# A change to a kernel

A Trainium2 kernel in raw Bass. Each change is traced through the code before it is run; then its result is given, and at the end why.

## The inputs

From the reference program:

~~~python
kernel_name = 'mk_flamingo_gated_d4_seqx_r4_6bbbd5'
~~~

The reference program's inputs, by name, type and shape:

~~~text
x: float32 [8, 256, 256]
ctx_1024: float32 [8, 77, 256]
mask_BxSxS2_bf1: bool [8, 256, 77]
g_xattn: float32 [4]
g_ffn: float32 [4]
L0_xattn_Wq: float32 [256, 256]
L0_xattn_bq: float32 [256]
L0_xattn_Wk: float32 [256, 256]
L0_xattn_bk: float32 [256]
L0_xattn_Wv: float32 [256, 256]
L0_xattn_bv: float32 [256]
L0_xattn_Wo: float32 [256, 256]
L0_xattn_bo: float32 [256]
L0_ffn_router_w: float32 [256, 8]
L0_ffn_router_b: float32 [8]
L0_ffn_sw1: float32 [256, 512]
L0_ffn_sb1: float32 [512]
L0_ffn_sw2: float32 [512, 256]
L0_ffn_sb2: float32 [256]
L0_ffn_rw1: float32 [8, 256, 512]
L0_ffn_rb1: float32 [8, 512]
L0_ffn_rw2: float32 [8, 512, 256]
L0_ffn_rb2: float32 [8, 256]
L1_xattn_Wq: float32 [256, 1024]
L1_xattn_Wkv: float32 [256, 2048]
L1_xattn_Wo: float32 [1024, 256]
L1_xattn_null_kv: float32 [2, 64]
L1_xattn_q_scale: float32 [64]
L1_xattn_k_scale: float32 [64]
L1_xattn_ln_in_g: float32 [256]
L1_xattn_ln_in_b: float32 [256]
L1_xattn_ln_ctx_g: float32 [256]
L1_xattn_ln_ctx_b: float32 [256]
L1_xattn_ln_out_g: float32 [256]
L1_xattn_ln_out_b: float32 [256]
L1_ffn_Wr: float32 [256, 8]
L1_ffn_br: float32 [8]
L1_ffn_W1: float32 [8, 256, 1024]
L1_ffn_b1: float32 [8, 1024]
L1_ffn_W2: float32 [8, 1024, 256]
L1_ffn_b2: float32 [8, 256]
L2_xattn_Wq: float32 [256, 1024]
L2_xattn_bq: float32 [1024]
L2_xattn_Wk: float32 [256, 1024]
L2_xattn_bk: float32 [1024]
L2_xattn_Wv: float32 [256, 1024]
L2_xattn_bv: float32 [1024]
L2_xattn_Wo: float32 [1024, 256]
L2_xattn_bo: float32 [256]
L2_ffn_gate_W: float32 [8, 256]
L2_ffn_gate_b: float32 [8]
L2_ffn_wi_W: float32 [1024, 256]
L2_ffn_wi_b: float32 [1024]
L2_ffn_wo_W: float32 [256, 1024]
L2_ffn_wo_b: float32 [256]
L2_ffn_lora_A: float32 [8, 4, 256]
L2_ffn_lora_B: float32 [8, 1024, 4]
L3_xattn_Wq: float32 [256, 256]
L3_xattn_bq: float32 [256]
L3_xattn_Wk: float32 [256, 256]
L3_xattn_bk: float32 [256]
L3_xattn_Wv: float32 [256, 256]
L3_xattn_bv: float32 [256]
L3_xattn_Wo: float32 [256, 256]
L3_xattn_bo: float32 [256]
L3_ffn_gate_w: float32 [8, 256]
L3_ffn_gate_bias: float32 [8]
L3_ffn_w1: float32 [8, 256, 256]
L3_ffn_w3: float32 [8, 256, 256]
L3_ffn_w2: float32 [8, 256, 256]
L3_ffn_sw1: float32 [512, 256]
L3_ffn_sw3: float32 [512, 256]
L3_ffn_sw2: float32 [256, 512]
~~~

## The kernel

This version passes the check below. Parts that the changes do not touch are left out, as marked.

~~~python
from contextlib import ExitStack
import concourse.bass as bass
import numpy as np
from concourse import mybir
F32 = mybir.dt.float32
F32R = mybir.dt.float32r
U8 = mybir.dt.uint8
I32 = mybir.dt.int32
ACT = mybir.ActivationFunctionType
ALU = mybir.AluOpType
AX = mybir.AxisListType
P = 128
NBATCH = 8
SEQ = 256
D = 256
DC = D // P
TOKENS = NBATCH * SEQ
TILES = TOKENS // P
TPB = SEQ // P
# ... lines 20 to 28 left out
BLOCK = 256
BLOCKS = (2 * TOKENS + 8 * (BLOCK - 1)) // BLOCK
# ... lines 31 to 57 left out
class Step:
    def __init__(self, engine, sem, per=0, base=0):
        self.engine, self.t = engine, Tally(sem, per, base)
    def round(self, i):
        self.t.round(i)
    def did(self, ins):
        self.t.add(ins)
    def then(self, ins):
        self.t.add(ins)
        self.engine.wait_ge(self.t.sem, self.t.value())
# ... lines 68 to 71 left out
def build(nc, dram, out, stages):
    with ExitStack() as whole:
# ... lines 74 to 81 left out
        def resident(name, shape, dt=F32):
            return whole.enter_context(nc.sbuf_tensor(name, shape, dt))
        psum = whole.enter_context(nc.psum_tensor("psum", [P, 8, BANK], F32))
# ... lines 85 to 93 left out
        stats = resident("stats", [P, TILES, 6])
        mv = resident("mv", [P, TILES, 2])
        var = resident("var", [P, TILES])
# ... lines 97 to 103 stand in the diff
        homes.update(rows_room(nc, stages))
# ... lines 105 to 114 stand in the diff
        attentions, expert_layers = stages[0::2], stages[1::2]
        assert all(kind == "a" for kind, n in attentions) and all(kind == "f" for kind, n in expert_layers)
        for (_, a), (_, f), following in zip(attentions, expert_layers, [n for kind, n in attentions[1:]] + [None]):
# ... lines 118 to 133 left out
def own_follows(n):
    return n + 1 < len(ATTN) and ATTN[n + 1]["l2norm"]
def shared_room(nc, stages):
    homes = {}
    for kind, n in stages:
# ... lines 139 to 160 left out
        for rows in takes:
# ... lines 162 to 165 left out
def rows_room(nc, stages):
    homes = {}
    for kind, n in stages:
        cfg = (ATTN if kind == "a" else FFN)[n]
        with ExitStack() as room:
            homes[cfg["name"], "xT"] = room.enter_context(nc.sbuf_tensor(f"{cfg['name']}_xT_home", [P, DC, TOKENS], F32))
    return homes
def query_weights(env, n):
    inner, w = HEADS * ATTN[n]["hd"], env["context_w"]
    names = ["wq"] + (["wqr"] if ATTN[n]["rope"] else [])
    first = 3 if ATTN[n]["hd"] == 16 else 1
    return {k: w[:, (first + j) * DC * inner:(first + j + 1) * DC * inner].rearrange("p (c i) -> p c i", c=DC)
            for j, k in enumerate(names)}
def rows_part(env, n, sb, xn, depth, bank, stated):
# ... lines 180 to 182 left out
    name, own = cfg["name"], cfg["l2norm"]
    xT = env["homes"][name, "xT"]
    banks, places = depth
    sems = {k: env["sem"](f"{name}r_{k}") for k in (
        "loaded", "chain", "var_done", "rstd_done", "once", "stats2", "x_normed", "x_turned", "x_out")}
# ... lines 188 to 195 left out
        step = Step(dve, sems["chain"], base=k)
# ... lines 197 to 201 left out
    def power(pool, k, tiles):
# ... lines 203 to 246 left out
    def turned_out(act, b):
# ... lines 248 to 271 left out
def context_part(env, n, sb, work, weights_loaded, rows):
    cfg = ATTN[n]
    nc, dram, psum, ident = env["nc"], env["dram"], env["psum"], env["ident"]
# ... lines 275 to 278 left out
    own, rope = cfg["l2norm"], cfg["rope"]
# ... lines 280 to 285 left out
    if own:
# ... lines 287 to 300 left out
        source = ctxnT
    else:
# ... lines 303 to 305 left out
        source = env["ctxT"]
# ... lines 307 to 320 left out
    sems = {k: env["sem"](f"{name}c_{k}") for k in (
        "early_in", "loaded", "null_in", "weights_in", "late_in", "chain", "cleared", "k_ready", "k_out", "v_ready", "v_out",
        "shaped", "bias_scaled", "cstats", "cvar_done", "crstd_done", "ctxn_done", "ctx_turned", "ctx_out", "squares",
        "squared", "inverted", "k_normed", "kn_turned", "kn_out")}
# ... lines 325 to 546 left out
    def values_out(dve, j):
# ... lines 548 to 553 left out
        if hd == 16:
            for odd in range(2):
                pairs = lambda v: v.rearrange("p (h o d) -> p h o d", o=2, d=hd)[:, :, odd, :]
# ... lines 557 to 565 left out
        step = Step(dve, sems["chain"])
# ... lines 567 to 573 left out
        step = Step(dve, sems["chain"])
# ... lines 575 to 588 left out
        step = Step(dve, sems["chain"])
# ... lines 590 to 622 left out
    return dict(own=own, load_early=load_early, load=load, load_late=load_late, normalise_start=normalise_start,
# ... lines 624 to 627 left out
                between=hd == 64 and not own, value_parts=len(v_list), rows=rows)
def emit_statistics(nc, dve, source, into, stats_done, var_done, rows=P, tiles=TILES, ready=False):
# ... lines 630 to 640 left out
def front_part(env, pair, n):
# ... lines 642 to 649 left out
    def sb(nm, shape, dt=F32):
        return pair.enter_context(nc.sbuf_tensor(f"{name}_{nm}", shape, dt))
# ... lines 652 to 661 left out
    else:
# ... lines 663 to 665 left out
        HC = UNIT // P
# ... lines 667 to 675 left out
    row = env["context_w"][:, spare_words:spare_words + D] if NB not in (0, E) else None
    if row is not None:
        loads += [(row[:], dram[f"{name}_b2"][NB - 1].partition_broadcast(P))]
    if routed and cfg["shared"]:
        HC = UNIT // P // (2 if cfg["act"] == "silu" else 1)
# ... lines 681 to 688 left out
    sems = {k: env["sem"](f"{name}f_{k}") for k in (
        "loaded", "stored", "chain", "var_done", "rstd_done", "normed", "row_gated", "row_added", "turned", "staged",
        "routed", "logits_out")}
    step = {}
# ... lines 693 to 701 left out
                sems["stored"], 16)
        sp.wait_ge(sems["loaded"], 16 * len(loads))
        if routed:
            sp.wait_ge(sems["stored"], 16 * NBATCH)
    def variance(dve, b):
        chain = step.setdefault("chain", Step(dve, sems["chain"]))
# ... lines 708 to 714 left out
    def power(pool, b):
# ... lines 716 to 743 left out
    def turned_out(act, b, bank):
# ... lines 745 to 770 left out
    f.update(load=load, store=store, variance=variance, power=power, normalise=normalise, turn=turn,
             turned_out=turned_out, route=route, logits_out=logits_out, turned_left=sems["staged"],
             logits_left=sems["logits_out"], gate_row=gate_row if row is not None else None, add_row=add_row)
    return f
def ffn_layer(env, scope, n, following, front):
    cfg = FFN[n]
    nc = env["nc"]
    def sb(name, shape, dt=F32):
        return scope.enter_context(nc.sbuf_tensor(f"{cfg['name']}_{name}", shape, dt))
    routed = cfg.get("routed", False)
    t = dict(front=front, last=following is None)
# ... lines 782 to 788 stand in the diff
        t["xh"], t["xl"] = (env["homes"][cfg["name"], k] for k in ("xh", "xl"))
        t["u3"] = sb("u3", [96, TOKENS], F32R)
    t["work"] = {"ctxnT": sb("spare", [P, DC * NBATCH * CTX])} if following is not None and own_follows(n) else {}
# ... lines 792 to 796 left out
        rows = rows_part(env, following, tables, *t["rows_places"](ATTN[following]), t["stated"])
    ahead = t["ahead"] = None if following is None else context_part(env, following, tables, t["work"], False, rows)
    with nc.Block() as block:
        @block.sync
        def _(sp):
            r_sync(sp)
# ... lines 803 to 810 stand in the diff
            e_gpsimd(pool)
            if ahead:
                t["operands_left"](pool)
# ... lines 814 to 834 left out
class Choice:
    def __init__(self, env, n, sb, sems, logits):
        nc, E = env["nc"], FFN[n]["experts"]
        self.nc, self.sems, self.logits, self.rank = nc, sems, logits, env["rank"]
# ... lines 839 to 846 left out
            self.sems["shifted"], 1)
    def exponentials(self, act):
        act.wait_ge(self.sems["shifted"], 1)
        self.nc.scalar.activation(self.b[:], self.a[:], ACT.Exp).then_inc(self.sems["exped"], 1)
# ... lines 851 to 853 left out
        dve.wait_ge(self.sems["exped"], 1)
# ... lines 855 to 867 left out
def find_rows(env, scope, n, t):
    cfg = FFN[n]
    nc, dram, psum, tg = env["nc"], env["dram"], env["psum"], env["tg"]
    before, ones, counting, marks, codes = (env[k] for k in ("before", "ones", "counting", "marks", "codes"))
    name, E = cfg["name"], cfg["experts"]
    gate = tg[:, 4 + n:5 + n]
    gates, logits, rb = t["gates"], t["front"]["logits"], t["front"]["rb"]
# ... lines 875 to 881 stand in the diff
    m2 = choose.m2
    thresholds, up_to = sb("thresholds", [P, E, 8]), sb("up_to", [P, E, E])
# ... lines 884 to 888 left out
    expert_f, rows_f = sb("expert_f", [P, BLOCKS]), sb("rows_f", [P, 2, TILES])
    consts = [(thresholds[:], dram["thresholds"]), (up_to[:], dram["up_to"]), (block_index[:], dram["block_index"])]
    low_row = sb("low_row", [P, 2 * TILES])
    reached, sums = sb("reached", [P, 2 * TILES]), sb("sums", [P, MARKS])
    source, wrapped = sb("source", [P, 2 * BLOCKS]), sb("wrapped", [P, 2 * BLOCKS])
# ... lines 894 to 900 stand in the diff
    def choose_two(dve, step):
# ... lines 902 to 911 left out
        nc.vector.tensor_tensor(oh1[:], oh1[:], oh2[:], ALU.add).then_inc(sems["chosen"], 1)
        dve.wait_ge(sems["chosen"], 1)
# ... lines 914 to 916 left out
            dve.wait_ge(sems["exped"], 1)
# ... lines 918 to 925 left out
    def place_rows(dve, step):
        pairs, wide = [P, TILES, E], [P, E, E]
        dve.wait_ge(sems["counted"], 1)
# ... lines 929 to 936 left out
        dve.wait_ge(sems["consts"], 16 * len(consts))
# ... lines 938 to 948 left out
        first = totals
        step.then(nc.vector.tensor_tensor(first[:], oh1[:], oh2[:], ALU.subtract))
# ... lines 951 to 957 stand in the diff
        nc.vector.tensor_scalar(t["block_expert"][:], expert_f[:], float(E - 1), None, ALU.min).then_inc(
            sems["blocks_done"], 1)
        t["beside"](dve, "rows")
        return first, have
    def invert_rows(dve, step):
        wide = [P, 2 * TILES, MARKS]
        rows = rows_f[:].rearrange("p k t -> p (k t)")
# ... lines 965 to 969 left out
            sems["coded"], 1)
        t["beside"](dve, "reached")
        dve.wait_ge(sems["chain"], step.t.value())
        for q in range(4):
# ... lines 974 to 976 left out
            nc.vector.tensor_tensor(same_row[:, some, :], low_row[:, some].unsqueeze(2).to_broadcast([P, 8, P]),
                                    counting[:, 0:P].unsqueeze(1).to_broadcast([P, 8, P]), ALU.is_equal).then_inc(
                                        sems["same"], 1)
        t["beside"](dve, "same")
    def decode_rows(dve, step):
# ... lines 982 to 990 stand in the diff
        first, spare = place_rows(dve, step)
# ... lines 992 to 999 left out
        pe.wait_ge(sems["chosen"], 1)
# ... lines 1001 to 1003 left out
                         stop=True).then_inc(sems["counted"], 1)
    def sum_codes(pe):
        pe.wait_ge(sems["coded"], 1)
        for j in range(2 * TILES):
            if j % 8 == 0:
                pe.wait_ge(sems["same"], j // 8 + 1)
            last = nc.tensor.matmul(psum[:, 7, 0:MARKS], same_row[:, j, :], at_least[:, j, :], start=(j == 0),
                                    stop=(j == 2 * TILES - 1))
        last.then_inc(sems["summed"], 1)
    t.update(count_chosen=count_chosen, sum_codes=sum_codes)
    return sync, vector
def choose_low_rank(env, scope, n, t):
# ... lines 1016 to 1018 left out
    def sb(nm, shape, dt=F32):
        return scope.enter_context(nc.sbuf_tensor(f"{name}_{nm}_sb", shape, dt))
    sems = {k: env["sem"](f"{name}_{k}") for k in ("chain", "shifted", "exped", "masked")}
    choose = Choice(env, n, sb, sems, t["front"]["logits"])
    um = t["um"] = sb("um", [P, TILES, 96])
    t.update(exponentials=choose.exponentials, masked=sems["masked"])
# ... lines 1025 to 1027 left out
        step = Step(dve, sems["chain"])
# ... lines 1029 to 1038 left out
def experts(env, scope, n, t):
    cfg = FFN[n]
    nc, dram, psum, x, ident, front = env["nc"], env["dram"], env["psum"], env["x"], env["ident"], t["front"]
    name, U = cfg["name"], cfg["units"]
    HC = UNIT // P
    xT, xh, xl, u3 = front["xT"], t["xh"], t["xl"], t["u3"]
    gate = env["tg"][:, 4 + n:5 + n]
    def sb(nm, shape, dt=F32):
        return scope.enter_context(nc.sbuf_tensor(f"{name}_{nm}_sb", shape, dt))
# ... lines 1048 to 1058 left out
    sems = {k: env["sem"](f"{name}x_{k}") for k in (
        "bias_in", "lora_in", "x_high", "x_low", "w1_high", "w1_low", "w2_high", "w2_low", "lora_high", "lora_low",
        "u_turned", "u_high", "u_low", "hidden", "product", "activated", "lowered", "added", "stated")}
# ... lines 1062 to 1083 left out
    def tensor(pe):
# ... lines 1085 to 1092 left out
        def first(u, c):
# ... lines 1094 to 1164 left out
    def vector(dve):
        def low(out, whole, part, sem):
            nc.vector.tensor_tensor(out, whole, part.bitcast(F32), ALU.subtract).then_inc(sems[sem], 1)
# ... lines 1168 to 1177 left out
        def first(u, c):
# ... lines 1179 to 1209 left out
    def operands_left(engine):
        engine.wait_ge(sems["product"], 4 * U * CHUNKS + PROD0)
    def banks_left(pe):
        pe.wait_ge(sems["activated"], HC * U * CHUNKS + HC)
        pe.wait_ge(sems["added"], 4 * U * CHUNKS + ADD0)
    def stated(dve, tiles):
        dve.wait_ge(sems["stated"], tiles)
# ... lines 1217 to 1223 stand in the diff
        act.sem_inc(sems["activated"], HC)
    def vector_credits(dve):
        dve.sem_inc(sems["lowered"], LOW0)
        dve.sem_inc(sems["added"], ADD0)
    return sync, gpsimd, tensor, scalar, vector, (tensor_credits, scalar_credits, vector_credits)
# ... lines 1229 to 1235 stand in the diff
    HC = HB // 2 if silu else HB
    func = {"gelu": ACT.Gelu, "relu": ACT.Relu, "silu": ACT.Silu}[cfg["act"]]
    shared = cfg["shared"]
    FIRST = (NBATCH // 2 + (shared == 1)) if shared else 0
# ... lines 1240 to 1252 stand in the diff
        return scope.enter_context(nc.sbuf_tensor(f"{name}_{nm}_sb", shape, dt))
    w1 = [sb(f"w1_{k}", [P, DC, UNIT]) for k in range(DEPTH * per_expert)]
    w2 = [sb(f"w2_{k}", [P, HC, D]) for k in range(DEPTH * per_expert)]
# ... lines 1256 to 1258 left out
    xT_all = t["front"]["xT"]
    PER_UNIT = 32
# ... lines 1261 to 1273 stand in the diff
        free = [w1[2][:].rearrange("p c i -> p (c i)"), w1[3][:].rearrange("p c i -> p (c i)"),
                w2[1][:].rearrange("p h d -> p (h d)"), w2[2][:].rearrange("p h d -> p (h d)")]
        return (lambda tile: free[tile // 4][:, tile % 4 * D:(tile % 4 + 1) * D]), (1, None), lambda b: psum[:, 7, :]
    def stated(dve, tiles):
        dve.wait_ge(sems["stated"], tiles)
    def batch_tiles(b):
        return slice(b * TPB, (b + 1) * TPB)
# ... lines 1281 to 1285 left out
    sems = {k: env["sem"](f"{name}x_{k}") for k in (
        ["stated", "output_stored", *(f"row_in{s}" for s in range(DEPTH)), "turned", "turned_out", "hidden_out", "multiplied", "result_out",
         "combined", "silu_out", "rows_in0", "hid_ready", "w1_high", "w1_low", "w2_high", "w2_low",
         "block_low", "rounded", "lowered", "rows_in1", "stored0", "stored1"]
        + [f"{kind}_in{k}" for k in range(DEPTH * per_expert) for kind in "wb"] + [f"gathered{k}" for k in range(RING)])}
    OUT = 1 if silu else HB
    MULTIPLIED0, HIDDEN0, RESULT0, STORED0, READY0 = 2, 2 * OUT, 1, 16, 2 * HB
    hid_ready = sems["hid_ready"]
    U0, R0 = len(HEAD) * shared, len(HEAD)
    hid_ps = lambda k: psum[:, 2 * k:2 * k + 2, :].rearrange("p b (m s) -> p (b m) s", s=BLOCK)
    y_ps = [psum[:, 4 + q, 0:D] for q in range(BT)]
# ... lines 1297 to 1305 stand in the diff
            body(b, b // DEPTH, b % DEPTH, BLOCKS - 1 - b)
    def begins(b):
# ... lines 1308 to 1315 left out
    def earlier(b, i, s):
        return (b - 1, i, s - 1) if s else (b - 1, i - 1, DEPTH - 1)
    def uses(i, s):
# ... lines 1319 to 1325 stand in the diff
            engine.wait_ge(sems[f"row_in{s}"], i * 16 + 16)
            last = nc.vector.tensor_tensor(result[s % 2][:], psum[:, 4:4 + BT, 0:D],
                                           b2_row[s][:].unsqueeze(1).to_broadcast([P, BT, D]), ALU.add)
        last.then_inc(sems["result_out"], 1)
# ... lines 1330 to 1336 stand in the diff
            units = [expert * per_expert + u for u in range(per_expert)]
            for u, unit in enumerate(units):
                k = s * per_expert + u
# ... lines 1340 to 1345 stand in the diff
            expert, units = what
            if b2_row:
                sp.dma_start(b2_row[s][:], dram[f"{name}_b2"][bass.ds(expert, 1), :].to_broadcast([P, D])).then_inc(
                    sems[f"row_in{s}"], 16)
            for u, unit in enumerate(units if not silu else []):
                k = s * per_expert + u
                sp.dma_start(b1[k][:], dram[f"{name}_b1"][:, bass.ds(unit, 1), :]).then_inc(sems[f"b_in{k}"], 16)
        sp.wait_ge(t["blocks_done"], 1)
        for b in range(DEPTH):
            biases(weights(b, b, False), b)
        sp.wait_ge(sems["turned"], 1)
        if t["ahead"]:
# ... lines 1358 to 1369 stand in the diff
            if shared:
                sp.wait_ge(sems["result_out"], R0 + BLOCKS + max(0, b + 1 - len(HEAD)) + RESULT0)
            sp.dma_start(env["out"][b].rearrange("(h p) d -> p h d", p=P), x[:, batch_tiles(b), :]).then_inc(
                sems["output_stored"], 16)
        sp.wait_ge(sems["output_stored"], 16 * NBATCH)
    t["store_output"] = store_output
    def gpsimd(pool):
# ... lines 1377 to 1383 stand in the diff
                column = t["token_of"][:, b * BT + h:b * BT + h + 1]
# ... lines 1385 to 1404 stand in the diff
            for m in range(HB):
# ... lines 1406 to 1409 left out
        def result_products(r, terms, begin, end):
            if begin:
                pe.wait_ge(sems["result_out"], r + RESULT0)
# ... lines 1413 to 1416 left out
                                            stop=(end and j == len(parts) - 1))
# ... lines 1418 to 1424 stand in the diff
                                               block_rows[s % 2][:, h, c * P:(c + 1) * P], ident[:])
            last.then_inc(sems["turned"], 1)
        def first(b, i, s, u):
# ... lines 1428 to 1430 left out
            if u == 0:
                pe.wait_ge(sems["block_low"], b + 1 + 2)
# ... lines 1433 to 1456 left out
        def body(b, i, s, ahead):
            for u in range(per_expert):
                if u + 1 < per_expert:
                    first(b, i, s, u + 1)
                elif ahead:
                    first(b + 1, *later(i, s, 1), 0)
                if u == per_expert - 1 and ahead >= 2:
                    turn(b + 2, *later(i, s, 2))
                second(b, i, s, u)
# ... lines 1466 to 1476 left out
        shared_blocks(TAIL, U0 + BLOCKS * per_expert, R0 + BLOCKS)
    def scalar(act):
# ... lines 1479 to 1485 stand in the diff
            nc.scalar.activation(hidden_h[q][:], hidden[q][:], ACT.Copy).then_inc(sems["rounded"], 1)
        def activate(v, q, bias):
            if silu:
                act.wait_ge(hid_ready, v * HB + (HC + READY0))
                nc.scalar.activation(silus[q][:], hid_ps(q)[:, 0:HC, :], func).then_inc(sems["silu_out"], 1)
# ... lines 1491 to 1500 left out
        def body(b, i, s, ahead):
            for u in range(per_expert):
                k, v = s * per_expert + u, b * per_expert + u
                if not silu:
                    act.wait_ge(sems[f"b_in{k}"], i * 16 + 16)
                activate(v + U0, k % 2, None if silu else b1[k])
                if u == 0 and not begins(b) and ahead >= 1:
                    take(b + 1, (s + 1) % 2)
                if silu:
                    round_hidden(v + U0, k % 2)
                if follows(ahead, u, 2):
                    round_, k2 = unit_later(i, s, u, 2)
                    act.wait_ge(sems[f"w_in{k2}"], round_ * PER_UNIT + PER_UNIT)
                    act.wait_ge(hid_ready, (v + U0) * HB + (HB + READY0))
                    nc.scalar.activation(w1h[k % 2][:], w1[k2][:], ACT.Copy).then_inc(sems["w1_high"], 1)
                if u == 0 and RESULT_ON_ACT and not begins(b):
                    take_result(act, *earlier(b, i, s))
                if W2_HIGH_ON_ACT and not (begins(b) and u == 0) and follows(ahead, u, 1):
                    round_, k1 = unit_later(i, s, u, 1)
                    act.wait_ge(sems["multiplied"], v + (U0 + MULTIPLIED0))
                    nc.scalar.activation(w2h[(k + 1) % 2][:], w2[k1][:], ACT.Copy).then_inc(sems["w2_high"], 1)
# ... lines 1522 to 1535 left out
    def gated(dve, v, q):
        dve.wait_ge(sems["silu_out"], v + 1)
        dve.wait_ge(hid_ready, v * HB + (HB + READY0))
        dve.wait_ge(sems["multiplied"], v + (MULTIPLIED0 - 1))
        nc.vector.tensor_tensor(hidden[q][:], silus[q][:], hid_ps(q)[:, HC:HB, :], ALU.mult).then_inc(
            sems["hidden_out"], 1)
    def shared_result(dve, b, v0):
        dve.wait_ge(sems["multiplied"], v0 + shared + MULTIPLIED0)
        where = slice(b * BT, (b + 1) * BT)
        nc.vector.scalar_tensor_tensor(x[:, where, :], psum[:, 4:4 + BT, 0:D], gate, x[:, where, :],
                                       ALU.mult, ALU.add).then_inc(sems["result_out"], 1)
# ... lines 1547 to 1570 left out
    def vector(dve):
        def shared_block(b, v0):
            for u in range(shared if silu else 0):
                gated(dve, v0 + u, (v0 + u) % 2)
            shared_result(dve, b, v0)
        def low(out, whole, part, sem):
# ... lines 1577 to 1583 stand in the diff
                if silu:
                    gated(dve, v + U0, q)
                    if not begins(b) and ahead >= 1:
                        split_block(b + 1, (s + 1) % 2)
                    dve.wait_ge(sems["rounded"], v + 1)
                else:
                    dve.wait_ge(sems["hidden_out"], v * OUT + (U0 * OUT + OUT + HIDDEN0))
                    nc.vector.tensor_copy(hidden_h[q][:], hidden[q][:]).then_inc(sems["rounded"], 1)
                    dve.wait_ge(sems["rounded"], v + 1)
                low(hidden_l[q], hidden[q], hidden_h[q], "lowered")
                if u == 0 and not silu and not begins(b) and ahead >= 1:
                    split_block(b + 1, (s + 1) % 2)
                if follows(ahead, u, 2):
                    dve.wait_ge(sems["w1_high"], v + 3)
                    low(w1l[q], w1[unit_later(i, s, u, 2)[1]], w1h[q], "w1_low")
                if u == 0 and not RESULT_ON_ACT and not begins(b):
                    take_result(dve, *earlier(b, i, s))
                if follows(ahead, u, 1):
                    raw = w2[unit_later(i, s, u, 1)[1]]
                    if not W2_HIGH_ON_ACT and not (begins(b) and u == 0):
                        round_, k1 = unit_later(i, s, u, 1)
                        dve.wait_ge(sems[f"w_in{k1}"], round_ * PER_UNIT + PER_UNIT)
                        dve.wait_ge(sems["multiplied"], v + (U0 + MULTIPLIED0))
                        nc.vector.tensor_copy(w2h[1 - q][:], raw[:]).then_inc(sems["w2_high"], 1)
                    dve.wait_ge(sems["w2_high"], v + 2)
# ... lines 1609 to 1620 stand in the diff
            gated(dve, 6, 0)
            shared_result(dve, 2, 4)
# ... lines 1623 to 1637 left out
        if not RESULT_ON_ACT:
            take_result(dve, BLOCKS - 1, (BLOCKS - 1) // DEPTH, (BLOCKS - 1) % DEPTH)
# ... lines 1640 to 1646 stand in the diff
            until = 2 * TILES if k + 1 == len(TAIL) else COMBINED[k]
            for j in range(combined, until):
                combine(j)
            combined = until
        ahead = t["ahead"] if t["ahead"] and t["ahead"]["between"] else None
# ... lines 1652 to 1656 left out
                ahead["rows"]["variance"](dve, j // 4 - 1, batch_tiles(j // 4 - 1))
            if ahead and j >= 8 and j % 4 == 0:
                ahead["rows"]["normalise"](dve, j // 4 - 2, j // 4 - 2)
        if not t["last"]:
            dve.wait_ge(sems["combined"], 2 * TILES)
            nc.vector.bn_stats(env["stats"][:, TILES - 1, :], x[:, TILES - 1, :]).then_inc(sems["stated"], 1)
        if ahead:
            ahead["rows"]["variance"](dve, NBATCH - 1, batch_tiles(NBATCH - 1))
# ... lines 1665 to 1667 left out
    def operands_left(engine):
        engine.wait_ge(sems["multiplied"], UNITS + MULTIPLIED0)
# ... lines 1670 to 1677 stand in the diff
    def scalar_credits(act):
        act.sem_inc(sems["hidden_out"], HIDDEN0)
        act.sem_inc(sems["turned_out"], 2)
    def vector_credits(dve):
        dve.sem_inc(sems["result_out"], RESULT0)
        dve.sem_inc(sems["block_low"], 2)
    return sync, gpsimd, tensor, scalar, vector, (tensor_credits, scalar_credits, vector_credits)
def attention_layer(env, scope, n, front):
# ... lines 1686 to 1691 left out
    def sb(nm, shape, dt=F32):
        return scope.enter_context(nc.sbuf_tensor(f"{name}_{nm}_sb", shape, dt))
# ... lines 1694 to 1701 left out
def first_rows_and_keys(env, scope, n):
    nc, dram, psum, x, g_all = env["nc"], env["dram"], env["psum"], env["x"], env["g_all"]
    name = ATTN[n]["name"]
    half_way = NBATCH // 2
    def sb(name_, shape, dt=F32):
        return scope.enter_context(nc.sbuf_tensor(f"{name}_{name_}", shape, dt))
    sems = {k: env["sem"](f"{name}s_{k}") for k in ("stated", "tables_in", "iota_made", "iota_out", "chain", "ctx_in", "wk_in", "wv_in", "ident_in", "rank_in",
                                                    "gates_in", "made", "tanhed")}
    x_in = [env["sem"](f"{name}s_x_in{b}") for b in range(NBATCH)]
    before, ones, counting, marks, codes = (env[k] for k in ("before", "ones", "counting", "marks", "codes"))
    position = sb("position", [P, 1])
    xn = sb("xn", [P, TILES, D])
    rows = rows_part(env, n, sb, lambda tile: xn[:, tile, :], (2, None), lambda b: psum[:, b % 2, :],
                     lambda dve, tiles: dve.wait_ge(sems["stated"], tiles))
    here = context_part(env, n, sb, {}, True, rows)
    weights = context_weights(env, n)
    batch_tiles = lambda b: slice(b * TPB, (b + 1) * TPB)
    with nc.Block() as block:
# ... lines 1720 to 1732 left out
            sp.dma_start(before[:], dram["before"]).then_inc(sems["tables_in"], 16)
# ... lines 1734 to 1743 left out
                rows["power"](pool, b, batch_tiles(b))
# ... lines 1745 to 1774 left out
        def _(dve):
            here["key_scales"](dve)
            for b in range(NBATCH + 1):
                if b < NBATCH:
                    dve.wait_ge(x_in[b], 16)
                    for tile in range(b * TPB, (b + 1) * TPB):
                        nc.vector.bn_stats(env["stats"][:, tile, :], x[:, tile, :]).then_inc(sems["stated"], 1)
# ... lines 1782 to 1785 left out
                here["values_out"](dve, j)
            step = Step(dve, sems["chain"])
# ... lines 1788 to 1793 stand in the diff
    cfg = ATTN[n]
    nc, dram, psum, x, ident, tg = env["nc"], env["dram"], env["psum"], env["x"], env["ident"], env["tg"]
    name, hd, keys, inner, NC = cfg["name"], cfg["hd"], cfg["keys"], t["inner"], t["NC"]
    xT, keysT, values = t["xT"], t["keysT"], t["values"]
    rope, own, mask = cfg["rope"], cfg["l2norm"], cfg["mask"]
    small = hd == 16
    gate = tg[:, n:n + 1]
    HALF = HEADS // 2
# ... lines 1802 to 1807 left out
    def sb(nm, shape, dt=F32):
        return scope.enter_context(nc.sbuf_tensor(f"{name}_{nm}_sb", shape, dt))
# ... lines 1810 to 1812 left out
    shifted = None if own else [sb(f"shifted{i}", [P, HALF, keys]) for i in range(2)]
# ... lines 1814 to 1848 left out
    sems = {k: env["sem"](f"{name}l_{k}") for k in (
        "loaded", "made", "q_ready", "q_out", "q_done", "sq_ready", "sq_copied", "sq_turned", "sq_out", "q_inverted",
        "scored", "s_free", "chain", "shift", "exped", "probs", "turned", "pt_out", "multiplied", "att_out",
        "y_ready", "y_out", "inv_spread", "inv_out", "topped", "row_added", "gated_row", "wo_in", "stats", "var_done", "rstd_done", "applied", "gained", "added")}
# ... lines 1853 to 1895 left out
    uses = []
# ... lines 1897 to 2451 left out
~~~

## The check

Each version is built for the chip and then run in the instruction-level simulator with its race detector on. The run must end, and the outputs must be finite and agree with the reference within bounds. A version can fail by a data race, a semaphore race, a deadlock, NaN or inf, wrong values, a read of memory that it has not written, or a refusal by the build. The simulator fills memory that was never written with NaN and refuses most reads of bytes that still belong to an earlier tile.

## Change 1, to the kernel above

~~~diff
--- before.py
+++ after.py
@@ -97,7 +97,7 @@
         rstd = resident("rstd", [P, TILES])
         before, ones = resident("before", [P, P]), resident("ones", [P, P])
         counting, marks = resident("counting", [P, P + 1]), resident("marks", [P, MARKS])
-        codes = resident("codes", [P, 2 * TILES])
+        codes, pads = resident("codes", [P, 2 * TILES]), resident("pads", [P, 2 * BLOCKS])
         context_w = resident("context_w", [P, 4 * DC * D * 2])
         homes = shared_room(nc, stages)
         resident("arena", [P, ARENA])
@@ -105,10 +105,11 @@
         resident("rows_room", [P, DC * TOKENS])
         env = dict(nc=nc, context_w=context_w, homes=homes, dram=dram, sem=sem, psum=psum, x=x, ident=ident, half=half, zero=zero, half32=half32, ctxT=ctxT, tg=tg,
                    rank=rank, stats=stats, mv=mv, var=var, rstd=rstd, before=before, ones=ones, counting=counting,
-                   marks=marks, codes=codes)
+                   marks=marks, codes=codes, pads=pads)
         if any(kind == "f" and FFN[n].get("routed") for kind, n in stages):
             env["normed_x"] = nc.dram_tensor("normed_x", (TOKENS, D), F32, kind="Internal").ap()
             env["sorted_y"] = nc.dram_tensor("sorted_y", (BLOCKS * BLOCK, D), F32, kind="Internal").ap()
+            env["slots"] = nc.dram_tensor("slots", (2 * TOKENS + BLOCKS * BLOCK, D), F32, kind="Internal").ap()
         env["context_ready"] = False
         env["out"] = out
         env["g_all"] = g_all
@@ -782,7 +783,7 @@
     if routed:
         t["xn_all"] = front["xn_all"]
         t["gates"] = sb("gates", [P, TILES, cfg["experts"]])
-        t["rows"] = sb("rows", [P, 2 * TILES], I32)
+        t["rows"] = sb("rows", [P, 2 * TILES], I32) if own_follows(n) else None
         t["chosen_gates"] = sb("chosen_gates", [P, 2, TILES])
         t["block_expert"] = sb("block_expert", [P, BLOCKS], I32)
     else:
@@ -803,8 +804,10 @@
             e_sync(sp)
             if ahead:
                 t["operands_left"](sp)
+                t["slots_left"](sp)
                 ahead["load_late"](sp)
             else:
+                t["slots_left"](sp)
                 t["store_output"](sp)
         @block.gpsimd
         def _(pool):
@@ -875,7 +878,7 @@
     def sb(nm, shape, dt=F32):
         return scope.enter_context(nc.sbuf_tensor(f"{name}_{nm}_sb", shape, dt))
     sems = {k: env["sem"](f"{name}_{k}") for k in (
-        "consts", "chain", "shifted", "exped", "coded", "same", "summed", "table_done", "chosen", "counted",
+        "consts", "chain", "shifted", "exped", "coded", "same", "summed", "table_done", "slots_done", "chosen", "counted",
         "rows_done", "blocks_done")}
     choose = Choice(env, n, sb, sems, logits)
     a, b, c, oh1, oh2 = choose.a, choose.b, choose.c, choose.oh1, choose.oh2
@@ -894,7 +897,10 @@
     at_least = env["homes"][name, "at_least"]
     same_row = t["xn_all"][:].rearrange("p t d -> p (t d)").rearrange("p (j r) -> p j r", r=P)
     t["token_of"] = sb("token_of", [P, 2 * BLOCKS], I32)
-    t.update({k: sems[k] for k in ("rows_done", "blocks_done", "table_done")}, exponentials=choose.exponentials)
+    direct = t["direct"] = not own_follows(n)
+    if direct:
+        t["slot_of"], unfilled = sb("slot_of", [P, 2 * BLOCKS], I32), sb("unfilled", [P, 2 * BLOCKS])
+    t.update({k: sems[k] for k in ("rows_done", "blocks_done", "table_done", "slots_done")}, exponentials=choose.exponentials)
     def sync(sp):
         for dst, src in consts:
             sp.dma_start(dst, src).then_inc(sems["consts"], 16)
@@ -951,7 +957,8 @@
         for k, choice in enumerate((first, oh2)):
             step.then(nc.vector.tensor_tensor(have[:], other[:], choice[:], ALU.mult))
             step.then(nc.vector.tensor_reduce(rows_f[:, k, :], have[:], AX.X, ALU.add))
-        nc.vector.tensor_copy(t["rows"][:], rows_f[:].rearrange("p k t -> p (k t)")).then_inc(sems["rows_done"], 1)
+        if not direct:
+            nc.vector.tensor_copy(t["rows"][:], rows_f[:].rearrange("p k t -> p (k t)")).then_inc(sems["rows_done"], 1)
         step.then(nc.vector.tensor_tensor(past[:], block_index[:], ends[:].unsqueeze(1).to_broadcast([P, BLOCKS, E]),
                                           ALU.is_ge))
         step.then(nc.vector.tensor_reduce(expert_f[:], past[:], AX.X, ALU.add))
@@ -982,9 +989,14 @@
         dve.wait_ge(sems["summed"], 1)
         step.then(nc.vector.tensor_copy(sums[:], psum[:, 7, 0:MARKS]))
         step.then(nc.vector.tensor_tensor(source[:], sums[:, 0:MARKS - 1], sums[:, 1:MARKS], ALU.subtract))
+        if direct:
+            step.did(nc.vector.tensor_scalar(unfilled[:], source[:], 0.0, None, ALU.is_equal))
         step.then(nc.vector.tensor_scalar(source[:], source[:], -1.0, 0.0, ALU.add, ALU.max))
         step.then(nc.vector.tensor_scalar(wrapped[:], source[:], float(TOKENS), -float(TOKENS), ALU.is_ge, ALU.mult))
         nc.vector.tensor_tensor(t["token_of"][:], source[:], wrapped[:], ALU.add).then_inc(sems["table_done"], 1)
+        if direct:
+            step.then(nc.vector.tensor_tensor(unfilled[:], unfilled[:], env["pads"][:], ALU.mult))
+            nc.vector.tensor_tensor(t["slot_of"][:], source[:], unfilled[:], ALU.add).then_inc(sems["slots_done"], 1)
     def vector(dve):
         step = Step(dve, sems["chain"])
         choose_two(dve, step)
@@ -1217,7 +1229,8 @@
     def rows_places(attention):
         ring = h32[:].rearrange("p h s -> p (h s)")
         return (lambda tile: ring[:, tile % 8 * D:(tile % 8 + 1) * D]), (2, 4), lambda b: psum[:, b % 2, :]
-    t.update(operands_left=operands_left, banks_left=banks_left, stated=stated, rows_places=rows_places)
+    t.update(operands_left=operands_left, banks_left=banks_left, stated=stated, rows_places=rows_places,
+             slots_left=lambda sp: None)
     def tensor_credits(pe):
         pe.sem_inc(sems["product"], PROD0)
     def scalar_credits(act):
@@ -1229,7 +1242,7 @@
 def routed_experts(env, scope, n, t):
     cfg = FFN[n]
     nc, dram, psum, x, ident = env["nc"], env["dram"], env["psum"], env["x"], env["ident"]
-    xs, ys = env["normed_x"], env["sorted_y"]
+    xs, ys, slots = env["normed_x"], env["sorted_y"], env["slots"]
     name, per_expert = cfg["name"], cfg["per_expert"]
     HB = UNIT // P
     silu = cfg["act"] == "silu"
@@ -1240,13 +1253,14 @@
     HEAD = range(0, FIRST)
     TAIL = range(FIRST, NBATCH if shared else 0)
     SUMS_AT = FIRST - 1 if shared == 1 else 5
-    COMBINED = (1, 7) if shared == 1 else (4, 12, 20)
+    COMBINED = (1, 7)
+    BETWEEN = (0, 2, 8, 14, 20, 26, 32, 32)
     gate, zero = env["tg"][:, 4 + n:5 + n], env["zero"][:]
     BT = BLOCK // P
     DEPTH = 4 // per_expert
     ROWS_IN = 16 * BT
-    own = own_follows(n)
-    RING = 8 if own else 16
+    own, direct = own_follows(n), t["direct"]
+    LEAD = 4
     W2_HIGH_ON_ACT = True
     RESULT_ON_ACT = not cfg["bias_rows"]
     def sb(nm, shape, dt=F32):
@@ -1261,13 +1275,17 @@
     home = lambda k: [env["homes"][name, f"{k}{q}"] for q in range(2)]
     hidden_h, hidden_l, block_rows = home("hidden_h"), home("hidden_l"), home("block_rows")
     w1h, w1l, w2h, w2l = home("w1h"), home("w1l"), home("w2h"), home("w2l")
-    block_T = [sb(f"block_T{s}", [P, DC, BLOCK]) for s in range(2)]
     block_h = [sb(f"block_h{s}", [P, DC, BLOCK], F32R) for s in range(2)]
     block_l = [sb(f"block_l{s}", [P, DC, BLOCK], F32R) for s in range(2)]
     hidden = [sb(f"hidden{s}", [P, HC, BLOCK]) for s in range(2)]
     silus = [sb(f"silus{s}", [P, HC, BLOCK]) for s in range(2)] if silu else None
     result = [sb(f"result{s}", [P, BT, D]) for s in range(2)]
-    gathered = [w1[j // 4][:].rearrange("p c i -> p (c i)")[:, j % 4 * D:(j % 4 + 1) * D] for j in range(RING)]
+    pairs = [v[:, c, :].rearrange("p (h d) -> p h d", d=D) for v in w1[0:2 if own else len(w1)] for c in range(DC)]
+    if direct:
+        pairs += [v[:, k:k + BT, :] for v in w2 for k in range(0, HC, BT)] + [v[:] for v in result]
+        pairs += [v[:].bitcast(F32).rearrange("p c (h d) -> p (c h) d", d=D) for v in block_h]
+    RING = min(len(pairs), 2 * NBATCH) if direct else len(pairs) * BT
+    gathered = [pairs[j // BT][:, j % BT, :] for j in range(RING)] if not direct else None
     def rows_places(attention):
         if not attention["l2norm"]:
             return (lambda tile: t["xn_all"][:, tile, :]), (4, None), lambda b: psum[:, b % 4, :]
@@ -1297,9 +1315,9 @@
     turn_ps = lambda s: psum[:, 6 + s, :].rearrange("p (c s) -> p c s", c=DC)
     def run(engine, body):
         rounds = (BLOCKS - max(DEPTH, 3)) // DEPTH
-        for b in range(DEPTH):
-            body(b, 0, b, max(DEPTH, 3))
-        with engine.Fori(1, rounds) as i:
+        for b in range(LEAD):
+            body(b, b // DEPTH, b % DEPTH, max(DEPTH, 3))
+        with engine.Fori(LEAD // DEPTH, rounds) as i:
             for s in range(DEPTH):
                 body(i * DEPTH + s, i, s, max(DEPTH, 3))
         for b in range(DEPTH * rounds, BLOCKS):
@@ -1319,7 +1337,10 @@
         return i * (DEPTH // 2) + s // 2
     def take_result(engine, b, i, s):
         engine.wait_ge(sems["multiplied"], b * per_expert + (per_expert + U0 + MULTIPLIED0))
-        engine.wait_ge(sems[f"stored{s % 2}"], uses(i, s) * 16 + STORED0)
+        if not direct:
+            engine.wait_ge(sems[f"stored{s % 2}"], uses(i, s) * 16 + STORED0)
+        elif not (isinstance(b, int) and b < 2):
+            engine.wait_ge(sems[f"stored{s % 2}"], uses(i, s) * (16 * BT))
         if RESULT_ON_ACT:
             last = nc.scalar.activation(result[s % 2][:], psum[:, 4:4 + BT, 0:D], ACT.Copy)
         else:
@@ -1330,7 +1351,7 @@
     def sync(sp):
         if own:
             t["ahead"]["load_early"](sp)
-        for s in range(2):
+        for s in range(0 if direct else 2):
             sp.dma_start(ys[s * BLOCK:s * BLOCK + P, :], env["ctxT"][:, 0, 0:D]).then_inc(sems[f"stored{s}"], 16)
         def weights(b, s, freed):
             expert = sp.value_load(t["block_expert"][0:1, bass.ds(b, 1)], min_val=0, max_val=cfg["experts"] - 1)
@@ -1340,6 +1361,8 @@
                 if freed:
                     sp.wait_ge(sems["w2_low"], (b - DEPTH) * per_expert + (u + 1))
                 sp.dma_start(w1[k][:], dram[f"{name}_w1"][unit]).then_inc(sems[f"w_in{k}"], 16)
+                if freed and direct and not silu and u == per_expert - 1:
+                    sp.wait_ge(sems["result_out"], (b - DEPTH) + (R0 + 1 + RESULT0))
                 sp.dma_start(w2[k][:], dram[f"{name}_w2"][unit]).then_inc(sems[f"w_in{k}"], 16)
             return expert, units
         def biases(what, s):
@@ -1358,12 +1381,28 @@
             t["ahead"]["load"](sp)
         def body(b, i, s, ahead):
             what = weights(b + DEPTH, s, True) if ahead >= DEPTH else None
-            sp.wait_ge(sems["result_out"], b + (R0 + 1 + RESULT0))
-            sp.dma_start(ys[bass.ds(b * BLOCK, BLOCK), :].rearrange("(h p) d -> p h d", p=P),
-                         result[s % 2][:]).then_inc(sems[f"stored{s % 2}"], 16)
+            if not direct:
+                sp.wait_ge(sems["result_out"], b + (R0 + 1 + RESULT0))
+                sp.dma_start(ys[bass.ds(b * BLOCK, BLOCK), :].rearrange("(h p) d -> p h d", p=P),
+                             result[s % 2][:]).then_inc(sems[f"stored{s % 2}"], 16)
             if what:
                 biases(what, s)
         run(sp, body)
+        if direct:
+            for s in range(2):
+                sp.wait_ge(sems[f"stored{s}"], 16 * BT * len(range(s, BLOCKS, 2)))
+            for j in range(RING):
+                load_slots(sp, j)
+    def load_slots(sp, j):
+        b, k = divmod(j, 2)
+        first = k * TOKENS + b * SEQ
+        sp.dma_start(pairs[j % RING], slots[first:first + SEQ, :].rearrange("(h p) d -> p h d", p=P)).then_inc(
+            sems[f"gathered{j % RING}"], 16)
+    def slots_left(sp):
+        for j in range(RING if direct else 2 * NBATCH, 2 * NBATCH):
+            b, k = divmod(j - RING, 2)
+            sp.wait_ge(sems["combined"], (b * TPB + TPB - 1) * 2 + k + 1)
+            load_slots(sp, j)
     def store_output(sp):
         for b in range(NBATCH):
             sp.wait_ge(sems["combined"], (b + 1) * 2 * TPB)
@@ -1377,7 +1416,7 @@
         if own:
             t["ahead"]["normalise_power"](pool)
         pool.wait_ge(t["table_done"], 1)
-        for b in range(BLOCKS):
+        def gather(b):
             if b >= 2:
                 pool.wait_ge(sems["turned"], b - 1)
             for h in range(BT):
@@ -1385,20 +1424,35 @@
                 nc.gpsimd.indirect_dma_start(block_rows[b % 2][:, h, :], None, xs,
                                              bass.IndirectOffsetOnAxis(ap=column, axis=0)).then_inc(
                                                  sems[f"rows_in{b % 2}"], 16)
+        def scatter(b):
+            pool.wait_ge(sems["result_out"], b + (R0 + 1 + RESULT0))
+            for h in range(BT):
+                column = t["slot_of"][:, b * BT + h:b * BT + h + 1]
+                nc.gpsimd.indirect_dma_start(slots, bass.IndirectOffsetOnAxis(ap=column, axis=0),
+                                             result[b % 2][:, h, :], None).then_inc(sems[f"stored{b % 2}"], 16)
+        if direct:
+            for b in range(4):
+                gather(b)
+            pool.wait_ge(t["slots_done"], 1)
+            for b in range(BLOCKS):
+                if b + 4 < BLOCKS:
+                    gather(b + 4)
+                scatter(b)
+            rows = t["ahead"]["rows"] if t["ahead"] and t["ahead"]["between"] else None
+            for b in range(NBATCH if rows else 0):
+                rows["power"](pool, b, batch_tiles(b))
+            return
+        for b in range(BLOCKS):
+            gather(b)
         for s in range(2):
             pool.wait_ge(sems[f"stored{s}"], STORED0 + 16 * len(range(s, BLOCKS, 2)))
-        rows = t["ahead"]["rows"] if t["ahead"] and t["ahead"]["between"] else None
         for j in range(2 * TILES):
             if j >= RING:
                 pool.wait_ge(sems["combined"], j - RING + 1)
-            if rows and j >= 8 and j % 4 == 0:
-                rows["power"](pool, j // 4 - 2, batch_tiles(j // 4 - 2))
             col = (j % 2) * TILES + j // 2
             nc.gpsimd.indirect_dma_start(gathered[j % RING], None, ys,
                                          bass.IndirectOffsetOnAxis(ap=t["rows"][:, col:col + 1], axis=0)).then_inc(
                                              sems[f"gathered{j % RING}"], 16)
-        for b in range(NBATCH - 2 if rows else NBATCH, NBATCH):
-            rows["power"](pool, b, batch_tiles(b))
     def tensor(pe):
         def hidden_products(v, q, terms):
             pe.wait_ge(sems["hidden_out"], v * OUT - OUT + HIDDEN0)
@@ -1418,7 +1472,7 @@
             last.then_inc(sems["multiplied"], 1)
         def turn(b, i, s):
             pe.wait_ge(sems[f"rows_in{s % 2}"], uses(i, s) * ROWS_IN + ROWS_IN)
-            pe.wait_ge(sems["turned_out"], b + 1)
+            pe.wait_ge(sems["block_low"], b + 1)
             for c in range(DC):
                 for h in range(BT):
                     last = nc.tensor.transpose(turn_ps(s % 2)[:, c, h * P:(h + 1) * P],
@@ -1479,7 +1533,6 @@
         def take(b, s):
             act.wait_ge(sems["turned"], b + 1)
             act.wait_ge(sems["block_low"], b + 1)
-            nc.scalar.activation(block_T[s][:], turn_ps(s), ACT.Copy)
             nc.scalar.activation(block_h[s][:], turn_ps(s), ACT.Copy).then_inc(sems["turned_out"], 1)
         def round_hidden(v, q):
             act.wait_ge(sems["hidden_out"], v + (1 + HIDDEN0))
@@ -1577,7 +1630,8 @@
             nc.vector.tensor_tensor(out[:], whole[:], part[:].bitcast(F32), ALU.subtract).then_inc(sems[sem], 1)
         def split_block(b, s):
             dve.wait_ge(sems["turned_out"], b + 1 + 2)
-            low(block_l[s], block_T[s], block_h[s], "block_low")
+            nc.vector.tensor_tensor(block_l[s][:], turn_ps(s), block_h[s][:].bitcast(F32), ALU.subtract).then_inc(
+                sems["block_low"], 1)
         def body(b, i, s, ahead):
             for u in range(per_expert):
                 v, q = b * per_expert + u, (s * per_expert + u) % 2
@@ -1609,12 +1663,18 @@
                     low(w2l[1 - q], raw, w2h[1 - q], "w2_low")
         def combine(j):
             tile, k = divmod(j, 2)
-            dve.wait_ge(sems[f"gathered{j % RING}"], 16 * (j // RING + 1))
+            if direct:
+                pair = tile // TPB * 2 + k
+                dve.wait_ge(sems[f"gathered{pair % RING}"], 16 * (pair // RING + 1))
+                row = pairs[pair % RING][:, tile % TPB, :]
+            else:
+                dve.wait_ge(sems[f"gathered{j % RING}"], 16 * (j // RING + 1))
+                row = gathered[j % RING]
             if j:
                 dve.wait_ge(sems["combined"], j)
             if j and k == 0 and not t["last"]:
                 nc.vector.bn_stats(env["stats"][:, tile - 1, :], x[:, tile - 1, :]).then_inc(sems["stated"], 1)
-            nc.vector.scalar_tensor_tensor(x[:, tile, :], gathered[j % RING],
+            nc.vector.scalar_tensor_tensor(x[:, tile, :], row,
                                            t["chosen_gates"][:, k, tile:tile + 1], x[:, tile, :],
                                            ALU.mult, ALU.add).then_inc(sems["combined"], 1)
         if silu:
@@ -1640,7 +1700,20 @@
         if shared:
             dve.wait_ge(sems["result_out"], R0 + BLOCKS + RESULT0)
         combined = 0
-        for k, b in enumerate(TAIL):
+        for k, b in enumerate(TAIL if silu else []):
+            v0 = U0 + BLOCKS * per_expert + k * shared
+            for u in range(shared):
+                gated(dve, v0 + u, (v0 + u) % 2)
+                if u == 0 and k:
+                    dve.wait_ge(sems["result_out"], R0 + BLOCKS + k + RESULT0)
+                until = BETWEEN[k * shared + u]
+                for j in range(combined, until):
+                    combine(j)
+                combined = until
+            if combined:
+                dve.wait_ge(sems["combined"], combined)
+            shared_result(dve, b, v0)
+        for k, b in enumerate([] if silu else TAIL):
             shared_block(b, U0 + BLOCKS * per_expert + k * shared)
             if k:
                 dve.wait_ge(sems["result_out"], R0 + BLOCKS + k + 1 + RESULT0)
@@ -1670,8 +1743,9 @@
     def banks_left(pe):
         pe.wait_ge(sems["hidden_out"], UNITS * OUT + HIDDEN0)
         pe.wait_ge(sems["result_out"], RESULTS + RESULT0)
-        pe.wait_ge(sems["turned_out"], BLOCKS + 2)
-    t.update(operands_left=operands_left, banks_left=banks_left, stated=stated, rows_places=rows_places)
+        pe.wait_ge(sems["block_low"], BLOCKS + 2)
+    t.update(operands_left=operands_left, banks_left=banks_left, stated=stated, rows_places=rows_places,
+             slots_left=slots_left)
     def tensor_credits(pe):
         pe.sem_inc(sems["multiplied"], MULTIPLIED0)
         pe.sem_inc(hid_ready, READY0)
@@ -1788,6 +1862,8 @@
             dve.wait_ge(sems["iota_out"], 1)
             step.did(nc.vector.tensor_scalar(marks[:], counting[:, 0:MARKS], float(P), None, ALU.mult))
             step.then(nc.vector.tensor_scalar(position[:], counting[:, P:P + 1], 1.0, None, ALU.add))
+            step.then(nc.vector.tensor_scalar(env["pads"][:], marks[:, 0:2 * BLOCKS], float(2 * TOKENS - 1), position[:],
+                                              ALU.add, ALU.add))
             step.then(nc.vector.tensor_scalar(codes[:], counting[:, 0:2 * TILES], float(P), position[:], ALU.mult, ALU.add))
             step.then(nc.vector.tensor_scalar(counting[:, 0:P], counting[:, 0:P], -float(P), None, ALU.add))
 def attend(env, scope, n, t, front):
~~~

### Trace

1. Hunks in order.
 - Resident `pads` [P, 2*BLOCKS], passed through `env`; DRAM `slots`, 2*TOKENS + BLOCKS*BLOCK rows.
 - `t["rows"]` only when `own_follows`.
 - `slots_left` on SP.
 - Semaphore `slots_done`; `direct`, `slot_of`, `unfilled`.
 - `rows` copy conditional; slot arithmetic in `decode_rows`.
 - `slots_left` stub for the low-rank layer.
 - `COMBINED`, `BETWEEN`, `LEAD`; `block_T` dropped; `pairs`, `RING`.
 - `run` unrolls 4 blocks.
 - `take_result` waits; SP `weights`/`body`, `load_slots`.
 - Pool `gather`/`scatter`.
 - `turn` waits `block_low`; `take` and `split_block` read PSUM.
 - `combine`; silu tail with `BETWEEN`; `banks_left`; `pads` fill.

2. `pads` and slot indices. BLOCKS = 6136 // 256 = 23, so 46 columns. `source` is 46 wide from `MARKS - 1`, so MARKS = 47 and `marks[:, 0:46]` fits. `marks` holds 128j and `position` p+1, so `pads` = 128j + 4095 + p + 1 = 4096 + 128j + p. The maximum is 4096 + 5760 + 127 = 9983, and `slots` has 4096 + 5888 = 9984 rows. Every index is in bounds. A filled row gets code-1 = k*2048 + token, an unfilled one its own pad, so no destination repeats within a scatter.

3. Order of that arithmetic. `step.did` on `marks` is tallied, and the `step.then` on `position` waits for both before `pads` reads them. In `decode_rows` `unfilled` reads `source`, then `source` is overwritten with no wait. Can the write overtake the read? The stale case the Trainium skill warns of is read-after-write. Here the read is the earlier one, and `unfilled` itself is read only after later `then` waits. `slot_of` reads `source`, which is unchanged after its `then`. Likely closed.

4. Turn path. `turn(b)` waits `block_low >= b+1`; with credit 2 this means `split_block(b-2)` has finished. That split waited `turned_out >= b-2+3`, so both readers of bank 6+s are done before PE rewrites it. Trips: b=0 needs 1 and b=1 needs 2, both met by credits; b=2 needs 3, after split 0. `take` and `split_block` read the bank in turn, the second behind `turned_out`. `split_block` has one PSUM and one SBUF input, which is legal. `first(b)` already waits `block_low` b+3, so `turn(b+2)` adds no new dependence. `banks_left` at 25 equals 23+2.

5. `take_result`, direct. For b<2 no store wait. For b=2, `uses` = 1, wait 32: scatter(0), two DMAs of 16. For b=22: DEPTH 2 gives `uses(11,0)` = 11, DEPTH 4 gives `uses(5,2)` = 11, and even blocks 0..20 number 11. Could scatter(b) fill the count for scatter(b-2)? It waits `result_out` of b, which follows `take_result(b)`, which waited for scatter(b-2). Not mixed. The unrolled LEAD = 4 keeps every b<2 an integer; the loop starts at 4//DEPTH.

6. Pool order for deadlock: gathers 0..3, then gather(b+4), scatter(b). gather(b+4) waits `turned >= b+3`, that is `turn(b+2)`, in PE body b. With two units per expert, `second(b)` for unit 0 precedes it, needing `take_result(b-1)`, needing scatter(b-3). The pool issued scatter(b-3) three scatters earlier. gather(b+3), which `turn(b+3)` needs, precedes scatter(b-1). No cycle. gather(2) and gather(3) wait only on turns 0 and 1, before `slots_done`; that comes from the vector right after `table_done`.

7. SP waits removed. The old body waited `result_out` before `biases`, guarding `b2_row` and `b1`. For non-silu the same bound, (b-DEPTH)+(R0+1+RESULT0), now stands in `weights` before the last w2 DMA, so it still precedes `biases`. For silu `b1` is skipped; whether silu has `b2_row` is in an omitted line. Does that wait starve the loads? At DEPTH 4, w2 of b+4 waits for result b, taken in body b+1; w1_high needs unit b+3 there, gated only by result b-1. At DEPTH 2 only the last unit is gated. It progresses.

8. `pairs`. UNIT/D must be 2, so each w1 gives two pairs. Non-silu direct: 8 + 8 from w2 already make 16. Silu (HC=2): 8 + 4 + 2 + 2 = 16. RING is 16, `slots_left` has no trips, and each `gathered` semaphore is used once. SP waits `stored` at 32*12 and 32*11, all 46 scatters, before overwriting w1, w2, result and block_h; the last result implies the last products. All 4096 real slots have a writer. `combine` takes pair tile//2*2+k, row tile%2, matching `first = k*TOKENS + b*SEQ`.

9. Non-direct layer: two w1 buffers, four pairs, RING 8 as before; `rows` remains. `rows_done` is never raised in direct layers; no printed line waits for it.

10. Silu tail. `gated(dve, 6, 0)` with `shared_result(dve, 2, 4)` shows shared = 2, TAIL 4..7, indices 0..7, which `BETWEEN` covers. At k=2 combines reach j=25, touching tile 12 before `shared_result(6)`; the wait `combined` orders them. The next combines sit behind the u==0 `result_out` wait. For shared 1, `COMBINED` (1,7) serves three tail blocks.

11. Question: at k=3, u=0 the combines run to 32, and j=30 would take `bn_stats` of tile 14 before `shared_result(7)` adds to it. This is wrong if the layer is not last. The following l2norm case is excluded: `free` slices 4*D columns from w2, so an own layer has HC=4, not silu. A `between` follower is excluded too, as the old tail also reached 32 and would have skipped its variances. That leaves silu last, or followed by an hd 16 attention; the deciding list is omitted. For last, `not t["last"]` skips the statistics, and `store_output` waits `result_out` R0+BLOCKS+4+RESULT0 for batch 7, closing the late add.

12. Space: +184 B resident, +368 B in a direct layer, against -4096 B for `block_T` and -128 B for `rows`. Small.

13. Weighing: the riskiest new access is the combine before the final shared add, closed for the last layer by `sp.wait_ge(sems["result_out"], ...)` in `store_output`. The remaining doubt is whether silu is last; if not, statistics would be wrong. The scatter ring is closed by `stored` at `uses(i, s) * (16 * BT)`. The forecast is a pass.

Verdict before the run: it passes the check (chance of passing: 77 in 100).

### Result

The version passed the check.

## Why change 1 passed

A near version failed with a data race:

~~~text
PsumBankConflict: PSUM bank conflict (core 0): DVE READ(psum) and the earlier PE WRITE(psum) both use PSUM bank 1, partitions 0-31, and nothing orders them: the earlier instruction is PE instruction #9040 and engine DVE is only synchronized with PE instructions through #9032.
Prior Instruction I-18745 :  PE Matmult out=[dt.float32@psum_set+768:[[4096, 128], [1, 256]]] in=[dt.float32@f3_xT_home_set+3072:[[4096, 128], [1, 256]], dt.float32@f3_w1s_1_set+896:[[1024, 128], [1, 128]]] start_tensor_calc=False stop_tensor_calc=True tile_size=(128, 128) tile_position=(0, 0)  update:S[f3x_hid_ready]++1
[cut]
~~~

From that version to this one:

~~~diff
--- before.py
+++ after.py
@@ -1702,15 +1702,16 @@
         combined = 0
         for k, b in enumerate(TAIL if silu else []):
+            v0 = U0 + BLOCKS * per_expert + k * shared
             for u in range(shared):
-                v = k * shared + u
-                gated(dve, U0 + BLOCKS * per_expert + v, v % 2)
+                gated(dve, v0 + u, (v0 + u) % 2)
                 if u == 0 and k:
                     dve.wait_ge(sems["result_out"], R0 + BLOCKS + k + RESULT0)
-                for j in range(combined, BETWEEN[v]):
+                until = BETWEEN[k * shared + u]
+                for j in range(combined, until):
                     combine(j)
-                combined = BETWEEN[v]
+                combined = until
             if combined:
                 dve.wait_ge(sems["combined"], combined)
-            shared_result(dve, b, U0 + (BLOCKS + k) * per_expert * 1 + k * (shared - per_expert))
+            shared_result(dve, b, v0)
         for k, b in enumerate([] if silu else TAIL):
             shared_block(b, U0 + BLOCKS * per_expert + k * shared)
~~~

The easiest place to break is the pairing of the silu tail with its PSUM half. In the code, `hid_ps` gives q=0 banks 0 and 1, and q=1 banks 2 and 3; `gated` reads `hid_ps(q)[:, HC:HB, :]`, which is bank 2q+1. Its waits count the global unit v, so q must be the parity of that same v. `v0 = U0 + BLOCKS * per_expert + k * shared` and `(v0 + u) % 2` keep them together.

The near version passed the same global unit to the waits but took `v % 2` from the tail-local `v = k * shared + u`. With BLOCKS = 23, one unit per silu expert (its line is left out, but an even number would make the two versions alike) and U0 = 4*2 = 8, the tail starts at unit 31: q should be 1, the near version used 0. Its other edited line, `U0 + (BLOCKS + k) * per_expert * 1 + k * (shared - per_expert)`, equals v0, so only the parity differs in effect.

The message fits: DVE reads bank 1, and PE writes at element 768, which is bank 1 column 256, raising `f3x_hid_ready`. DVE is synchronized only through #9032, the write is #9040. Likely the reader is `gated` for unit 31 and the writer belongs to unit 32. The Trainium skill states the rule: a PE write and a Vector read of one bank and quadrant must be ordered.

On a chip. No chip run of this version is shown, and a pass in the simulator leaves that open.

The trace in hindsight. The forecast was right. Steps 4, 5 and 8 close the turn banks, the scatter ring and the slot buffers with recounted numbers. Step 10 covers the silu tail but checks only `BETWEEN` and the order of the combines; it never tests `(v0 + u) % 2` against the waits on v, which is where the near version broke. Step 11 rests on left-out lines for whether silu is the last layer; the pass settles that no harmful late `bn_stats` arises in this configuration. Step 7 left open whether silu has `b2_row`; the pass shows no race there.

To carry over. When a tail loop over double-buffered PSUM halves is rewritten, check that the buffer parity comes from the same global unit number as the semaphore waits, including an odd starting offset such as 31.
